# A change to a kernel

A Trainium2 kernel in raw Bass for eight cores. Each change is traced through the code before it is run; then its result is given, and at the end why.

## The inputs

From the reference program:

~~~python
kernel_name = 'mk_seq_postln_d1_jaxref_r4_085bc8'
~~~

The reference program's inputs, by name, type and shape, before any split over the cores:

~~~text
L0_attn_x: float32 [8, 1024, 256]
L0_attn_ln_gamma: float32 [256]
L0_attn_ln_beta: float32 [256]
L0_attn_Wq: float32 [256, 256]
L0_attn_bq: float32 [256]
L0_attn_Wk: float32 [256, 256]
L0_attn_bk: float32 [256]
L0_attn_Wv: float32 [256, 256]
L0_attn_bv: float32 [256]
L0_attn_Wo: float32 [256, 256]
L0_attn_bo: float32 [256]
L0_ffn_W_r: float32 [256, 256]
L0_ffn_W_k: float32 [256, 256]
L0_ffn_W_v: float32 [256, 256]
L0_ffn_mu_r: float32 [256]
L0_ffn_mu_k: float32 [256]
~~~

## The kernel

This version passes the check below. Parts that the changes do not touch are left out, as marked.

~~~python
from contextlib import ExitStack
# ... lines 2 to 8 stand in the diff
NCORES = 8
P = 128
L, D = 1024, 256
H, DH = 16, 16
HG = 4
NG = H // HG
NT = L // P
CH = 512
CT = CH // P
HALVES = L // CH
KC = D // P
PAIR = DH // 2
ROWS = PAIR * H
FEED = ((0, 2), (2, 4), (4, 6), (6, 7), (7, 8))
FEED_PLACE = ((0, 0), (1, 0), (0, 0), (1, 0), (1, 1))
BEFORE = {2: 0, 3: 1, 4: 1}
NE = len(FEED)
# ... lines 26 to 38 stand in the diff
GAMMA, BETA, BQ, BK, BV, MU_R, MU_K = range(len(VECTORS))
S1_BANKS, S2_BANKS, ACC, DENSE = (0, 1, 2), (3, 4, 5), 6, 7
N1, N2 = len(S1_BANKS), len(S2_BANKS)
STAGES = [(t0, t1, g) for t0, t1 in ((0, CT), (CT, CT + ET), (CT + ET, NT)) for g in range(NG)]
# ... lines 43 to 56 stand in the diff
    order = before[:1]
    for j in range(max(t0, t1 - t0)):
        order += diagonal[j:j + 1] + before[1 + j:2 + j]
    return [(j, max(0, j - t0) * P, j >= t0) for j in order]
ITEMS = [first_pass_items(t0, t1) for t0, t1, g in STAGES]
UNITS = [(n, *u) for n, (t0, t1, g) in enumerate(STAGES) for u in second_pass_units(t0, t1)]
WIDTH = [(STAGES[n][1] - STAGES[n][0]) * P - o for n, j, o, _ in UNITS]
# ... lines 64 to 70 stand in the diff
READY = [max(n for n, (t0, t1, g) in enumerate(STAGES) if t0 < FEED[e][1] <= t1) for e in range(NE)]
READ_BY = {"vproj": "vout", "oturn": "onorm", "aturn": "atT", "oproj": "y", "yturn": "y1T", "kproj": "relu", "rproj": "gate",
           "kv": "ff"}
def attention_order():
    steps, now = [], 30.0
    free = {"DVE": now, "ACT": now, "POOL": now, "SP": now}
    stacks = [[31.5 + 2.2 * g for g in range(NG)], [55 + 3 * g for g in range(NG)]]
    shifted, banks, opened = [1e9] * NS, {}, set()
    last_use = dict.fromkeys(range(1 + N1), 0.0)
    items = [(n, i) for n in range(NS) for i in range(len(ITEMS[n]))]
    item, entry, piece = 0, 0, 0
# ... lines 82 to 88 stand in the diff
    def cost(step):
        kind = step[0]
        return {"mturn": 0.1, "vproj": 0.9, "oturn": 0.45, "aturn": 0.45, "yturn": 0.45}.get(kind, 2.0)
    def feed_forward(e):
        half = (FEED[e][1] - FEED[e][0]) / ET
# ... lines 94 to 103 left out
    while item < len(items) or piece < len(PIECES) or chains or feed < NE:
# ... lines 105 to 118 left out
        chains = [c for c in chains if c[1]]
# ... lines 120 to 130 left out
        s1_open = len(s1_read) < N1 or s1_read[-N1] <= now
        n = items[item][0] if item < len(items) else 0
        if turns and s1_open:
            step = turns[0][1].pop(0)[0]
            steps.append(step)
# ... lines 136 to 149 stand in the diff
        elif piece < len(PIECES) and cut.get(PIECES[piece][0], 1e9) <= now:
            U, k = PIECES[piece]
# ... lines 152 to 154 left out
            if U == LAST_UNIT[UNITS[U][0]] and piece == LAST_PIECE[U] + 1:
                m = UNITS[U][0]
# ... lines 157 to 175 stand in the diff
            steps.append(step)
            now += cost(step)
# ... lines 178 to 184 left out
STEPS, DENSE_BANK = attention_order()
def slots(kinds, number):
    which = [s for s in STEPS if s[0] in kinds]
    return {s: (k % number, k // number) for k, s in enumerate(which)}
S1_SLOT = slots(("max", "mturn"), N1)
# ... lines 190 to 192 left out
    for step, b in DENSE_BANK.items():
# ... lines 194 to 196 left out
DENSE_SLOT = dense_slots()
def program(nc, x, vectors, wq, wk, wv, bo, wo, wr, wkk, wvv, cos, sin, out):
    ctx = ExitStack()
    with ctx:
        scope = [ctx]
        def sb(name, shape, dt=F32):
            return scope[-1].enter_context(nc.sbuf_tensor(name, shape, dt))
        def dram(name, shape, dt):
            return nc.dram_tensor(name, shape, dt, kind="Internal").ap()
        def sem(name):
# ... lines 207 to 235 stand in the diff
        NORM0, NORM1, NORM2 = 0, HALVES, HALVES + NE
        stats = sb("stats", [P, HALVES + 2 * NE, CT, 6])
# ... lines 238 to 249 left out
        late_q = sb("late_q", [P, 2, CH])
# ... lines 251 to 258 stand in the diff
        probs = sb("probs", [P, RING, HG, CH])
# ... lines 260 to 271 left out
        s_vectors, s_bo, s_ones = sem("vectors_loaded"), sem("bo_loaded"), sem("ones_rows_loaded")
        s_w = {n: sem(f"w_{n}_loaded") for n in weight}
        s_table = [sem(f"tables_loaded{u}") for u in range(HALVES)]
        s_written = [sem(f"parts_written{u}") for u in range(HALVES)]
        s_stack = [[sem(f"stack_loaded{u}{g}") for g in range(NG)] for u in range(HALVES)]
# ... lines 277 to 286 stand in the diff
        s_xn, s_turned, s_xnT = sem("x_normalised"), sem("x_turned"), sem("xnT_out")
        s_proj = {n: sem(f"{n}_projected") for n in "qk"}
        s_mul = {n: sem(f"{n}_products") for n in "qk"}
# ... lines 290 to 297 stand in the diff
        s2_filled = [sem(f"second_scores{s}") for s in range(N2)]
        s2_read = [sem(f"weights_made{s}") for s in range(N2)]
        s_highest, s_splitstep, s_split = sem("highest"), sem("max_split_steps"), sem("max_split")
        s_cut, s_pv = sem("diagonal_cut"), sem("values_summed")
        s_osum, s_orec, s_onorm = sem("sums_out"), sem("sums_reciprocal"), sem("attention_normalised")
# ... lines 303 to 318 left out
        def tokens(u):
            return slice(u * CH, (u + 1) * CH)
# ... lines 321 to 334 left out
        with nc.Block() as block:
            @block.sync
            def _(sp):
                def load_weight(n):
                    sp.dma_start(w_sb[n][:, :, :], weight[n].rearrange("(k p) n -> p k n", p=P)).then_inc(s_w[n], 16)
# ... lines 340 to 342 left out
                def load_tables(u):
# ... lines 344 to 371 stand in the diff
                load_weight("q")
                load_weight("o")
                sp.dma_start(bo_row[:, :], bo).then_inc(s_bo, 16)
                load_x(1)
                load_tables(0)
# ... lines 377 to 387 stand in the diff
                for step in STEPS:
# ... lines 389 to 393 left out
                    elif kind == "mwrite":
# ... lines 395 to 398 left out
                        sp.wait_ge(s1_read[slot], use + 1)
                        sp.dma_start(m_dram[n, 0:number], mturn[0:number, n % 2, :]).then_inc(s_mwrite[n], 16)
                    elif kind == "mload":
# ... lines 402 to 410 stand in the diff
                        sp.dma_start(out[step_tokens(e)].rearrange("(t p) d -> p t d", p=P), tiled(zo, e))\
                          .then_inc(s_out[e], 16)
                for e in range(NE):
                    sp.wait_ge(s_out[e], 16)
            @block.gpsimd
            def _(pool):
                constant = [0]
                def link(ins):
                    constant[0] += 1
                    ins.then_inc(s_const, 1)
                    pool.wait_ge(s_const, constant[0])
                variances = [0]
                def reciprocal_deviation(norm, i, tiles, moments, done):
# ... lines 424 to 427 left out
                        .then_inc(s_vare, 1)
# ... lines 429 to 471 stand in the diff
                    pool.tensor_tensor(dst[:, :, :], late_q[:, :, :],
                                       table[:, tokens(1)].unsqueeze(1).to_broadcast([P, 2, CH]), ALU.mult)\
# ... lines 474 to 487 stand in the diff
                    if kind == "cut":
                        U = step[1]
# ... lines 490 to 515 left out
            def _(dve):
# ... lines 517 to 535 left out
                def products(n, u, c):
# ... lines 537 to 542 left out
                    ins.then_inc(s_mul[n], 1)
                def rotate(n, u):
# ... lines 545 to 557 stand in the diff
                rotate("k", 0)
                dve.wait_ge(s_rot["k"], 2)
# ... lines 560 to 582 stand in the diff
                    ins.then_inc(s_splitstep, 1)
                    dve.wait_ge(s_splitstep, splits[0])
                for step in STEPS:
                    kind = step[0]
                    if kind == "max":
# ... lines 588 to 591 left out
                        bank = banks[S1_BANKS[slot]]
# ... lines 593 to 608 stand in the diff
                        m = HG * (t1 - t0)
                        for i in range(max(0, len(ITEMS[n]) - N1), len(ITEMS[n])):
                            slot, use = S1_SLOT["max", n, i]
                            dve.wait_ge(s1_read[slot], use + 1)
# ... lines 613 to 616 left out
                    elif kind == "split":
# ... lines 618 to 620 left out
                        if n:
# ... lines 622 to 634 stand in the diff
                        slot, use = S1_SLOT["mturn", n]
# ... lines 636 to 642 stand in the diff
                        t0, t1, g = STAGES[n]
# ... lines 644 to 713 left out
            def _(act):
                def turn_out(u):
                    for k in range(KC):
                        act.wait_ge(s_turned, KC * u + k + 1)
# ... lines 718 to 730 stand in the diff
                        act.wait_ge(*filled(("vproj", t)))
                        act.activation(v_pad[:, t, :, 0:DH], bank_of(("vproj", t))[:, 0:D].rearrange("p (h d) -> p h d", h=H),
# ... lines 733 to 760 stand in the diff
                        i = step[1]
                        U, heads = ENTRIES[i]
                        w = WIDTH[U]
# ... lines 764 to 770 stand in the diff
                        n = step[1]
# ... lines 772 to 809 left out
            def _(pe):
# ... lines 811 to 829 left out
                def rows_times(bank, src, w, tiles=ET):
# ... lines 831 to 834 left out
                    return ins
# ... lines 836 to 843 stand in the diff
                for k in range(KC):
                    pe.matmul(banks[S2_BANKS[2]][:, 0:D], col[:, BV, k:k + 1].to_broadcast([P, P]), w_sb["o"][:, k, :],
                              start=(k == 0), stop=False)
                pe.matmul(banks[S2_BANKS[2]][:, 0:D], ones_row[:, :], bo_row[:, :], start=False, stop=True)\
# ... lines 848 to 854 stand in the diff
                project("q", 1)
# ... lines 856 to 858 left out
                def opened(step):
                    b, use = DENSE_SLOT[step]
                    if use:
                        pe.wait_ge(dense_read[b], use)
                    elif b:
                        pe.wait_ge(s1_read[b - 1], S1_USES[b - 1])
# ... lines 865 to 896 stand in the diff
                        U, heads = ENTRIES[i]
# ... lines 898 to 915 stand in the diff
                        g = STAGES[n][2]
# ... lines 917 to 1023 left out
~~~

## The check

Each version is built for the chip and then run in the instruction-level simulator with its race detector on. The run must end, and the outputs must be finite and agree with the reference within bounds. A version can fail by a data race, a semaphore race, a deadlock, NaN or inf, wrong values, a read of memory that it has not written, or a refusal by the build. The simulator fills memory that was never written with NaN and refuses most reads of bytes that still belong to an earlier tile.

## Change 1, to the kernel above

~~~diff
--- before.py
+++ after.py
@@ -2,7 +2,8 @@
 import concourse.bass as bass
 from concourse import mybir
 F32 = mybir.dt.float32
-BF16 = mybir.dt.bfloat16
+F16 = mybir.dt.float16
+I32 = mybir.dt.int32
 ALU = mybir.AluOpType
 ACT = mybir.ActivationFunctionType
 AX = mybir.AxisListType
@@ -26,13 +27,18 @@
 ET = max(t1 - t0 for t0, t1 in FEED)
 ST = ET * P
 EPS = 1e-5
-LOWEST = -3.0e38
-QPART = (0, 1, 2, 0, 1, 0)
-KPART = (0, 0, 0, 1, 1, 2)
+QPART = (0, 0, 1)
+KPART = (0, 1, 0)
 SLOTS = len(QPART)
-QRUNS = ((0, 3), (3, 2), (5, 1))
 STACK = SLOTS * DH
-SHIFT = 3
+SHIFT = 2
+HALF = P // 2
+PAIRS = H // 2
+GP = HG // 2
+MSCALE = 2.0 ** -14
+MASKED, SELECT = -65504.0, 32768.0
+TINY = 1e-30
+EXPONENT_MASK = 0x7F800000
 VW = 32
 RING = 4
 VECTORS = ("gamma", "beta", "bq", "bk", "bv", "mu_r", "mu_k")
@@ -43,14 +49,15 @@
 NS = len(STAGES)
 WARM = 36
 def packed(w):
-    n = max(1, min(HG, CH // w))
-    return [tuple(range(h, h + n)) for h in range(0, HG, n)]
+    if w <= CH // 2:
+        return [((0, 2), (1, 3))]
+    return [((0,), (1,)), ((2,), (3,))]
 def first_pass_items(t0, t1):
     out = []
     for t in range(t0, t1):
         for half in range(t // CT + 1):
             w = CH if half < t // CT else (t % CT + 1) * P
-            out += [(t, half, heads, w, half == t // CT) for heads in packed(w)]
+            out += [(t, half, heads, w, half == t // CT) for both in packed(w) for heads in both]
     return out
 def second_pass_units(t0, t1):
     before, diagonal = list(range(t0)), list(range(t0, t1))
@@ -64,7 +71,7 @@
 FIRST_UNIT = [min(U for U, u in enumerate(UNITS) if u[0] == n) for n in range(NS)]
 LAST_UNIT = [max(U for U, u in enumerate(UNITS) if u[0] == n) for n in range(NS)]
 DIAGONAL = [U for U, u in enumerate(UNITS) if u[3]]
-ENTRIES = [(U, heads) for U in range(len(UNITS)) for heads in packed(WIDTH[U])]
+ENTRIES = [(U, heads) for U in range(len(UNITS)) for both in packed(WIDTH[U]) for heads in both]
 LAST_ENTRY = [max(i for i, e in enumerate(ENTRIES) if e[0] == U) for U in range(len(UNITS))]
 PIECES = [(U, k) for U in range(len(UNITS)) for k in range(2 if WIDTH[U] > CH // 2 else 1)]
 LAST_PIECE = [max(i for i, p in enumerate(PIECES) if p[0] == U) for U in range(len(UNITS))]
@@ -82,7 +89,7 @@
     s1_read, s2_read, cut = [], [], {}
     normed, feed, ahead = [1e9] * NS, 0, set()
     chains = [[time, [(("write", n, 1, p), "SP", 0.6)]] for n, p, time in
-              (("k", 0, 31), ("q", 0, 36), ("k", 1, 38), ("k", 2, 40), ("q", 1, 47), ("q", 2, 48))]
+              (("k", 0, 31), ("k", 1, 33), ("q", 0, 36), ("q", 1, 40))]
     chains += [[now, [step for t in range(NT) for step in ((("vproj", t), "PE"), (("vout", t), "ACT", 0.3))]]]
     chains += [[60 + 8 * e, [(("x2", e), "POOL", 1.2 * (FEED[e][1] - FEED[e][0]))]] for e in range(NE)]
     chains += [[48 + 3 * g, [(("stack", 1, g), "SP", 2.0)]] for g in range(NG)]
@@ -136,14 +143,15 @@
             now += 0.1
             turns[0][0] = now + 0.15
             s1_read.append(now + 0.4)
-        elif item < len(items) and s1_open and all(stacks[u][STAGES[n][2]] <= now for u in range(STAGES[n][0] // CT + 1)):
-            _, i = items[item]
-            t, half, heads, w, _ = ITEMS[n][i]
-            steps.append(("max", n, i))
-            now += len(heads) * w / 2300
-            free["DVE"] = max(free["DVE"], now + 0.1) + len(heads) * (w / 960 + 0.075)
-            s1_read.append(free["DVE"] + 0.05)
-            item += 1
+        elif (item < len(items) and (len(s1_read) < N1 - 1 or s1_read[1 - N1] <= now)
+              and all(stacks[u][STAGES[n][2]] <= now for u in range(STAGES[n][0] // CT + 1))):
+            for _, i in items[item:item + 2]:
+                t, half, heads, w, _ = ITEMS[n][i]
+                steps.append(("max", n, i))
+                now += len(heads) * w / 4000
+                free["DVE"] = max(free["DVE"], now + 0.1) + len(heads) * w / 960 + 0.08
+                s1_read.append(free["DVE"] + 0.05)
+            item += 2
             if i == len(ITEMS[n]) - 1:
                 chains.append([free["DVE"], [(("highest", n), "DVE", 0.1), (("split", n), "DVE", 0.5), (("mturn", n), "PE"),
                                              (("mrow", n), "DVE", 0.2), (("mwrite", n), "SP", 0.3), (("mload", n), "SP", 0.3)]])
@@ -157,19 +165,19 @@
                 chains.append([now, [(("osum", m), "ACT", 0.5), (("oturn", m), "PE"), (("onorm", m), "DVE", 0.5)]])
                 if m + 1 < NS:
                     cut.update({V: max(cut[V], now + 0.7) for V in cut if V == FIRST_UNIT[m + 1]})
-        elif (entry < len(ENTRIES) and (len(s2_read) < N2 or s2_read[-N2] <= now)
+        elif (entry < len(ENTRIES) and (len(s2_read) < N2 - 1 or s2_read[1 - N2] <= now)
               and shifted[UNITS[ENTRIES[entry][0]][0]] <= now
               and (ENTRIES[entry][0] < RING or LAST_PIECE[ENTRIES[entry][0] - RING] < piece)):
-            U, heads = ENTRIES[entry]
-            steps.append(("weights", entry))
-            now += len(heads) * WIDTH[U] / 2300
-            free["ACT"] = max(free["ACT"], now + 0.1) + len(heads) * WIDTH[U] / 1200 + 0.06
-            s2_read.append(free["ACT"] + 0.05)
-            if entry == LAST_ENTRY[U]:
-                cut[U] = 1e9 if U in DIAGONAL else free["ACT"] + 0.1
-                if U in DIAGONAL:
-                    chains.append([free["ACT"], [(("cut", U), "POOL", 0.6)]])
-            entry += 1
+            for U, heads in ENTRIES[entry:entry + 2]:
+                steps.append(("weights", entry))
+                now += len(heads) * WIDTH[U] / 4600
+                free["ACT"] = max(free["ACT"], now + 0.1) + len(heads) * WIDTH[U] / 1200 + 0.1
+                s2_read.append(free["ACT"] + 0.05)
+                if entry == LAST_ENTRY[U]:
+                    cut[U] = 1e9 if U in DIAGONAL else free["ACT"] + 0.1
+                    if U in DIAGONAL:
+                        chains.append([free["ACT"], [(("cut", U), "POOL", 0.6)]])
+                entry += 1
         elif fills:
             step = fills[0][1].pop(0)[0]
             ahead.discard(step)
@@ -207,29 +215,39 @@
             return ctx.enter_context(nc.semaphore(name))
         banks = [ctx.enter_context(nc.psum_tensor(f"bank{i}", [P, CH], F32)) for i in range(8)]
         dense_bank = [banks[DENSE]] + [banks[b] for b in S1_BANKS]
-        q_dram = dram("q_parts", [HALVES, 3, 2, ROWS, CH], BF16)
-        k_dram = dram("k_parts", [HALVES, SLOTS, 2, ROWS, CH], BF16)
-        m_dram = dram("max_rows", [NS, SHIFT * HG * CT, P], BF16)
+        q_dram = dram("q_parts", [HALVES, SLOTS, 2, ROWS, CH], F16)
+        k_dram = dram("k_parts", [HALVES, SLOTS, 2, ROWS, CH], F16)
+        m_dram = dram("max_rows", [NS, SHIFT * HG * CT, P], F16)
         ident = sb("ident", [P, P])
-        ident16 = sb("ident16", [P, P], BF16)
-        causal = sb("causal", [P, CH], BF16)
+        ident16 = sb("ident16", [P, P], F16)
+        mask = sb("mask", [P, 2, 2, P], F16)
+        ones_square = sb("ones_square", [P, P])
         weight = {"k": wk, "q": wq, "v": wv, "o": wo, "kk": wkk, "r": wr, "vv": wvv}
         w_sb = {n: sb(f"w_{n}", [P, KC, D]) for n in weight}
         col = sb("col", [P, len(VECTORS), KC])
         bo_row = sb("bo_row", [1, D])
         bias = sb("bias", [P, D])
         ones_row = sb("ones_row", [1, P])
-        ones16 = sb("ones16", [SHIFT, CH], BF16)
+        ones16 = sb("ones16", [SHIFT, CH], F16)
         x_sb = sb("x_sb", [P, NT, D])
-        q_st = sb("q_stack", [P, H, L], BF16)
-        k_st = sb("k_stack", [P, H, L], BF16)
+        q_st = sb("q_stack", [P, PAIRS, L], F16)
+        k_st = sb("k_stack", [P, PAIRS, L], F16)
         v_pad = sb("v_padded", [P, NT, H, VW])
-        junk = sb("junk", [P, N1, CH], BF16)
+        squares = sb("squares", [P, D])
+        row_sum = sb("row_sum", [P, 2, KC])
+        col_square = sb("col_square", [P, 4, KC])
+        g_square = sb("g_square", [P, KC])
+        bound_part = sb("bound_part", [P, 2, 2 * KC + 1])
+        bound = sb("bound", [P, 2])
+        quarter = sb("quarter", [P, 2])
+        root = sb("root", [P, 2])
+        ratio = sb("ratio", [P, 1])
+        scale = sb("scale", [P, 2])
+        bq_scaled = sb("bq_scaled", [P, KC])
         mx = sb("mx", [P, 2, 2, HG * CT])
         mhigh = sb("mhigh", [P, 2, HG * CT])
-        mrest = sb("mrest", [P, HG * CT])
-        mparts = sb("mparts", [P, SHIFT * HG * CT], BF16)
-        mturn = sb("mturn", [SHIFT * HG * CT, 2, P], BF16)
+        mparts = sb("mparts", [P, SHIFT * HG * CT], F16)
+        mturn = sb("mturn", [SHIFT * HG * CT, 2, P], F16)
         osum = sb("osum", [P, 2, CH])
         orec = sb("orec", [P, NS, CT * HG])
         y1T = sb("y1T", [P, KC, L + 1])
@@ -251,8 +269,8 @@
         late_mulc = sb("late_mulc", [P, 2, CH])
         late_muls = sb("late_muls", [P, 2, CH])
         rot = {n: sb(f"rot_{n}", [P, 2, CH]) for n in "qk"}
-        rest = {n: sb(f"rest_{n}", [P, 2, CH]) for n in "qk"}
-        parts = {n: sb(f"parts_{n}", [P, HALVES, 3, 2, CH], BF16) for n in "qk"}
+        late_k = sb("late_k", [P, 2, CH])
+        parts = {n: sb(f"parts_{n}", [P, HALVES, 2, 2, CH], F16) for n in "qk"}
         scope.pop().close()
         scope.append(ExitStack())
         ctx.callback(scope[-1].close)
@@ -277,10 +295,15 @@
         s_mwrite = [sem(f"max_rows_written{n}") for n in range(NS)]
         s_mload = [sem(f"max_rows_loaded{n}") for n in range(NS)]
         s_out = [sem(f"out_written{e}") for e in range(NE)]
-        WRITTEN = 16 * 3 * 3
-        STACKED = 16 * (len(QRUNS) + 1)
-        s_const, s_ident, s_causal, s_vones = sem("constant_steps"), sem("ident_set"), sem("causal_set"), sem("v_ones_set")
-        s_onesrow, s_exponent, s_scaled, s_zero = sem("ones_set"), sem("exponent_set"), sem("q_weights_scaled"), sem("zero_set")
+        WRITTEN = 16 * 2 * 2 * 2
+        STACKED = 16 * 2 * 2
+        MLOADED = 16 * 2
+        s_const, s_ident, s_mask, s_vones = sem("constant_steps"), sem("ident_set"), sem("mask_set"), sem("v_ones_set")
+        s_onesrow, s_exponent, s_zero = sem("ones_set"), sem("exponent_set"), sem("zero_set")
+        s_maskcopy = sem("mask_copied")
+        s_squares, s_boundpart, s_boundsum = sem("weights_squared"), sem("bound_parts"), sem("bound_summed")
+        s_bound, s_root, s_scalestep, s_scale = sem("bound_out"), sem("bound_roots"), sem("scale_steps"), sem("scales")
+        s_bqscaled = sem("q_bias_scaled")
         s_bias, s_biasout, s_doubled, s_x2 = sem("bias_summed"), sem("bias_out"), sem("x_doubled"), sem("x2_made")
         s_stats, s_mv0, s_mv1, s_mv2 = sem("stats"), sem("mean_var0"), sem("mean_var1"), sem("mean_var2")
         s_vare, s_rdev0, s_rdev1, s_rdev2 = sem("var_eps"), sem("rdev0"), sem("rdev1"), sem("rdev2")
@@ -290,8 +313,7 @@
         s_late, s_latemul = sem("late_q_out"), sem("late_q_products")
         s_rot = {n: sem(f"{n}_rotated") for n in "qk"}
         s_high = {n: sem(f"{n}_high") for n in "qk"}
-        s_rest = {n: sem(f"{n}_rest") for n in "qk"}
-        s_middle = {n: sem(f"{n}_middle") for n in "qk"}
+        s_latek = sem("late_k_scaled")
         s_low = {n: sem(f"{n}_low") for n in "qk"}
         s1_filled = [sem(f"first_scores{s}") for s in range(N1)]
         s1_read = [sem(f"first_scores_read{s}") for s in range(N1)]
@@ -344,28 +366,24 @@
                     sp.dma_start(cos_sb[:, tokens(u)], cos[:, tokens(u)]).then_inc(s_table[u], 16)
                     sp.dma_start(sin_sb[:, tokens(u)], sin[:, tokens(u)]).then_inc(s_table[u], 16)
                 def write_part(n, u, part):
-                    made = (s_high, s_middle, s_low)[part][n]
-                    if n == "q":
-                        sp.wait_ge(made, 2 * u + 2)
-                        sp.dma_start(q_dram[u, part].rearrange("c p t -> p c t"), parts["q"][:, u, part])\
+                    made = (s_high, s_low)[part][n]
+                    kept, which = (q_dram, QPART) if n == "q" else (k_dram, KPART)
+                    held = [s for s in range(SLOTS) if which[s] == part]
+                    step = held[1] - held[0] if len(held) > 1 else 1
+                    for c in range(2):
+                        sp.wait_ge(made, 2 * u + c + 1)
+                        sp.dma_start(kept[u, held[0]:held[-1] + 1:step, c].rearrange("s p t -> p s t"),
+                                     parts[n][:, u, part, c].unsqueeze(1).to_broadcast([P, len(held), CH]))\
                           .then_inc(s_written[u], 16)
-                    else:
-                        s0, number = KPART.index(part), KPART.count(part)
-                        for c in range(2):
-                            sp.wait_ge(made, 2 * u + c + 1)
-                            sp.dma_start(k_dram[u, s0:s0 + number, c].rearrange("s p t -> p s t"),
-                                         parts["k"][:, u, part, c].unsqueeze(1).to_broadcast([P, number, CH]))\
-                              .then_inc(s_written[u], 16)
                 def load_stacks(u, g):
-                    heads = slice(g * HG, (g + 1) * HG)
+                    pairs = slice(g * GP, (g + 1) * GP)
                     sp.wait_ge(s_written[u], WRITTEN)
-                    sp.dma_start(k_st[0:STACK, heads, tokens(u)],
-                                 k_dram[u].rearrange("s c (r h) t -> (s c r) h t", h=H)[:, heads, :])\
-                      .then_inc(s_stack[u][g], 16)
-                    for s0, number in QRUNS:
-                        sp.dma_start(q_st[s0 * DH:(s0 + number) * DH, heads, tokens(u)],
-                                     q_dram[u, 0:number].rearrange("s c (r h) t -> (s c r) h t", h=H)[:, heads, :])\
-                          .then_inc(s_stack[u][g], 16)
+                    for odd in range(2):
+                        rows_of = slice(odd * HALF, odd * HALF + STACK)
+                        for stack, kept in ((k_st, k_dram), (q_st, q_dram)):
+                            sp.dma_start(stack[rows_of, pairs, tokens(u)],
+                                         kept[u].rearrange("s c (r h o) t -> o (s c r) h t", h=PAIRS, o=2)[odd, :, pairs, :])\
+                              .then_inc(s_stack[u][g], 16)
                 load_x(0)
                 sp.dma_start(col[:, :, :].rearrange("p n k -> p (n k)"), vectors).then_inc(s_vectors, 16)
                 load_weight("k")
@@ -377,11 +395,14 @@
                 load_weight("v")
                 load_tables(1)
                 sp.wait_ge(s_onesrow, 1)
-                sp.dma_start(k_st[STACK:STACK + SHIFT].rearrange("s h (u t) -> s (h u) t", t=CH),
-                             ones16[:, :].unsqueeze(1).to_broadcast([SHIFT, H * HALVES, CH])).then_inc(s_ones, 16)
+                for odd in range(2):
+                    sp.dma_start(k_st[odd * HALF + STACK:odd * HALF + STACK + SHIFT].rearrange("s h (u t) -> s (h u) t", t=CH),
+                                 ones16[:, :].unsqueeze(1).to_broadcast([SHIFT, PAIRS * HALVES, CH])).then_inc(s_ones, 16)
+                sp.wait_ge(s_mask, 2)
+                sp.dma_start(mask[HALF:P], mask[0:HALF]).then_inc(s_maskcopy, 16)
                 for n in ("kk", "r", "vv"):
                     load_weight(n)
-                for n, part in (("k", 0), ("k", 1), ("q", 0), ("k", 2), ("q", 1), ("q", 2)):
+                for n, part in (("k", 0), ("k", 1), ("q", 0), ("q", 1)):
                     write_part(n, 0, part)
                 for g in range(NG):
                     load_stacks(0, g)
@@ -402,9 +423,11 @@
                         n = step[1]
                         t0, t1, g = STAGES[n]
                         sp.wait_ge(s_mwrite[n], 16)
-                        sp.dma_start(q_st[STACK:STACK + SHIFT, g * HG:(g + 1) * HG, t0 * P:t1 * P],
-                                     m_dram[n, 0:SHIFT * HG * (t1 - t0)]
-                                     .rearrange("(s h t) n -> s h (t n)", s=SHIFT, h=HG)).then_inc(s_mload[n], 16)
+                        for odd in range(2):
+                            sp.dma_start(q_st[odd * HALF + STACK:odd * HALF + STACK + SHIFT, g * GP:(g + 1) * GP, t0 * P:t1 * P],
+                                         m_dram[n, 0:SHIFT * HG * (t1 - t0)]
+                                         .rearrange("(s h o t) n -> o s h (t n)", s=SHIFT, h=GP, o=2)[odd])\
+                              .then_inc(s_mload[n], 16)
                     elif kind == "out":
                         e = step[1]
                         sp.wait_ge(s_zo, e + 1)
@@ -429,43 +452,48 @@
                     pool.wait_ge(s_vare, variances[0])
                     pool.tensor_tensor(rdev[:, n, 0:tiles], vare[:, n, 0:tiles], exponent[:, 0:tiles], ALU.pow)\
                         .then_inc(done, 1)
-                def rest_part(n, u):
+                def low_part(n, u):
+                    scaled = late_k if n == "k" else rot["q"]
                     for c in range(2):
                         pool.wait_ge(s_high[n], 2 * u + c + 1)
-                        if u:
-                            pool.wait_ge(s_middle[n], 2 * (u - 1) + c + 1)
-                            pool.wait_ge(s_low[n], 2 * (u - 1) + c + 1)
-                        pool.tensor_tensor(rest[n][:, c, :], rot[n][:, c, :], parts[n][:, u, 0, c], ALU.subtract)\
-                            .then_inc(s_rest[n], 1)
-                def low_part(n, u):
-                    for c in range(2):
-                        pool.wait_ge(s_middle[n], 2 * u + c + 1)
-                        pool.wait_ge(s_rest[n], 2 * u + c + 1)
-                        pool.tensor_tensor(parts[n][:, u, 2, c], rest[n][:, c, :], parts[n][:, u, 1, c], ALU.subtract)\
+                        pool.tensor_tensor(parts[n][:, u, 1, c], scaled[:, c, :], parts[n][:, u, 0, c], ALU.subtract)\
                             .then_inc(s_low[n], 1)
                 pool.memset(exponent[:, :], -0.5).then_inc(s_exponent, 1)
                 link(pool.memset(ident[:, :], 0.0))
                 pool.affine_select(out=ident[:, :], in_=ident[:, :], compare_op=ALU.not_equal, fill=1.0,
                                    base=0, pattern=[[-1, P]], channel_multiplier=1).then_inc(s_ident, 1)
                 pool.memset(ones_row[:, :], 1.0)
-                pool.memset(ones16[:, :], 1.0).then_inc(s_onesrow, 1)
+                pool.memset(ones16[:, :], 1.0 / MSCALE).then_inc(s_onesrow, 1)
+                pool.memset(ones_square[:, :], 1.0)
+                pool.memset(quarter[:, 0:1], -0.25)
+                pool.memset(quarter[:, 1:2], 0.25)
+                link(pool.memset(bound_part[:, :, 2 * KC:], TINY))
                 pool.wait_ge(s_exponent, 1)
                 reciprocal_deviation(NORM0, 0, CT, s_mv0, s_rdev0)
-                pool.wait_ge(s_w["q"], 16)
                 pool.wait_ge(s_vectors, 16)
-                pool.tensor_scalar(col[:, BQ, :], col[:, BQ, :], DH ** -0.5, 1.0, ALU.mult, ALU.mult)
-                pool.tensor_scalar(w_sb["q"][:, :, :], w_sb["q"][:, :, :], DH ** -0.5, 1.0, ALU.mult, ALU.mult)\
-                    .then_inc(s_scaled, 1)
+                link(pool.tensor_tensor(col_square[:, :, :], col[:, 0:4, :], col[:, 0:4, :], ALU.mult))
+                link(pool.tensor_tensor(g_square[:, :], col_square[:, GAMMA, :], col_square[:, BETA, :], ALU.add))
+                pool.tensor_scalar(bound_part[:, :, KC:2 * KC], col_square[:, BQ:BK + 1, :], 1.0, 1.0, ALU.mult, ALU.mult)
+                pool.wait_ge(s_squares, 2 * KC)
+                for n in range(2):
+                    link(pool.tensor_tensor(bound_part[:, n, 0:KC], row_sum[:, n, :], g_square[:, :], ALU.mult))
+                pool.tensor_scalar(bound_part[:, :, 0:KC], bound_part[:, :, 0:KC], float(D), 1.0, ALU.mult, ALU.mult)\
+                    .then_inc(s_boundpart, 1)
+                pool.wait_ge(s_bound, 1)
+                pool.tensor_tensor(root[:, :], bound[:, :], quarter[:, :], ALU.pow).then_inc(s_root, 1)
                 reciprocal_deviation(NORM0, 1, CT, s_mv0, s_rdev0)
+                pool.wait_ge(s_scale, 1)
+                pool.tensor_tensor(bq_scaled[:, :], col[:, BQ, :], scale[:, 0:1].to_broadcast([P, KC]), ALU.mult)\
+                    .then_inc(s_bqscaled, 1)
+                link(pool.memset(mask[0:HALF], 0.0))
+                pool.affine_select(out=mask[0:HALF, 0], in_=mask[0:HALF, 0], compare_op=ALU.not_equal, fill=SELECT,
+                                   base=0, pattern=[[HALF, 2], [-1, P]], channel_multiplier=1).then_inc(s_mask, 1)
+                pool.affine_select(out=mask[0:HALF, 1], in_=mask[0:HALF, 1], compare_op=ALU.is_ge, fill=MASKED,
+                                   base=0, pattern=[[HALF, 2], [-1, P]], channel_multiplier=1).then_inc(s_mask, 1)
                 pool.memset(v_pad[:, :, :, DH:], 1.0).then_inc(s_vones, 1)
                 pool.wait_ge(s_ident, 1)
                 link(pool.tensor_copy(ident16[:, :], ident[:, :]))
-                link(pool.memset(causal[:, :], 0.0))
-                pool.affine_select(out=causal[:, CH - P:], in_=causal[:, CH - P:], compare_op=ALU.is_ge,
-                                   fill=LOWEST, base=0, pattern=[[-1, P]], channel_multiplier=1).then_inc(s_causal, 1)
                 pool.memset(y1T[:, :, 0:1], 0.0).then_inc(s_zero, 1)
-                rest_part("k", 0)
-                low_part("k", 0)
                 pool.wait_ge(s_late, 2)
                 pool.wait_ge(s_table[1], 32)
                 for table, dst in ((cos_sb, late_mulc), (sin_sb, late_muls)):
@@ -474,14 +502,12 @@
                         .then_inc(s_latemul, 1)
                 pool.wait_ge(s_latemul, 2)
                 pool.wait_ge(s_high["q"], 2)
-                pool.wait_ge(s_rest["q"], 2)
+                pool.wait_ge(s_low["q"], 2)
                 pool.tensor_tensor(rot["q"][:, 0, :], late_mulc[:, 0, :], late_muls[:, 1, :], ALU.subtract)\
                     .then_inc(s_rot["q"], 1)
                 pool.tensor_tensor(rot["q"][:, 1, :], late_muls[:, 0, :], late_mulc[:, 1, :], ALU.add)\
                     .then_inc(s_rot["q"], 1)
-                rest_part("k", 1)
                 low_part("k", 1)
-                rest_part("q", 1)
                 low_part("q", 1)
                 for step in STEPS:
                     kind = step[0]
@@ -545,13 +571,39 @@
                     dve.wait_ge(s_mul[n], 2 * u + 2)
                     dve.tensor_tensor(rot[n][:, 0, :], mulc[:, 0, :], muls[:, 1, :], ALU.subtract).then_inc(s_rot[n], 1)
                     dve.tensor_tensor(rot[n][:, 1, :], muls[:, 0, :], mulc[:, 1, :], ALU.add).then_inc(s_rot[n], 1)
+                def low_part(n):
+                    sigma = scale[:, 0:1] if n == "q" else scale[:, 1:2]
+                    for c in range(2):
+                        dve.wait_ge(s_rot[n], c + 1)
+                        dve.wait_ge(s_high[n], c + 1)
+                        dve.scalar_tensor_tensor(out=parts[n][:, 0, 1, c], in0=rot[n][:, c, :], scalar=sigma,
+                                                 in1=parts[n][:, 0, 0, c], op0=ALU.mult, op1=ALU.subtract)\
+                           .then_inc(s_low[n], 1)
+                def sum_bounds():
+                    dve.wait_ge(s_boundsum, 1)
+                    dve.tensor_reduce(bound[:, :], banks[S2_BANKS[2]][:, 0:2 * (2 * KC + 1)].rearrange("p (n j) -> p n j", n=2),
+                                      AX.X, ALU.add).then_inc(s_bound, 1)
+                def finish_scales():
+                    dve.wait_ge(s_root, 1)
+                    dve.scalar_tensor_tensor(out=ratio[:, :], in0=root[:, 0:1], scalar=DH ** -0.25, in1=root[:, 1:2],
+                                             op0=ALU.mult, op1=ALU.mult).then_inc(s_scalestep, 1)
+                    dve.wait_ge(s_scalestep, 1)
+                    dve.tensor_scalar(scale[:, 0:1].bitcast(I32), ratio[:, :].bitcast(I32), EXPONENT_MASK, None,
+                                      ALU.bitwise_and).then_inc(s_scalestep, 1)
+                    dve.wait_ge(s_scalestep, 2)
+                    dve.reciprocal(ratio[:, :], scale[:, 0:1]).then_inc(s_scalestep, 1)
+                    dve.wait_ge(s_scalestep, 3)
+                    dve.tensor_scalar(scale[:, 1:2], ratio[:, :], DH ** -0.5, 1.0, ALU.mult, ALU.mult).then_inc(s_scale, 1)
                 for u in range(HALVES):
                     src = x_sb[:, u * CT:(u + 1) * CT]
                     dve.wait_ge(s_x[u], 16)
                     moments(NORM0, u, src, CT, s_mv0)
                     if u:
+                        finish_scales()
                         dve.wait_ge(s_turned, KC * u)
                     normalise(NORM0, u, src, xn, CT, s_mv0, s_rdev0, s_xn)
+                    if not u:
+                        sum_bounds()
                 dve.wait_ge(s_table[0], 32)
                 products("k", 0, 0)
                 products("k", 0, 1)
@@ -560,23 +612,13 @@
                 products("q", 0, 0)
                 products("q", 0, 1)
                 rotate("q", 0)
-                for c in range(2):
-                    dve.wait_ge(s_rot["q"], c + 1)
-                    dve.wait_ge(s_high["q"], c + 1)
-                    dve.tensor_tensor(rest["q"][:, c, :], rot["q"][:, c, :], parts["q"][:, 0, 0, c], ALU.subtract)\
-                       .then_inc(s_rest["q"], 1)
-                for c in range(2):
-                    dve.wait_ge(s_middle["q"], c + 1)
-                    dve.wait_ge(s_rest["q"], c + 1)
-                    dve.tensor_tensor(parts["q"][:, 0, 2, c], rest["q"][:, c, :], parts["q"][:, 0, 1, c], ALU.subtract)\
-                       .then_inc(s_low["q"], 1)
+                low_part("k")
+                low_part("q")
                 dve.wait_ge(s_table[1], 32)
                 products("k", 1, 0)
                 products("k", 1, 1)
                 dve.wait_ge(s_high["k"], 2)
-                dve.wait_ge(s_rest["k"], 2)
                 rotate("k", 1)
-                dve.wait_ge(s_causal, 1)
                 splits = [0]
                 def split_link(ins):
                     splits[0] += 1
@@ -593,16 +635,11 @@
                         dve.wait_ge(s1_filled[slot], use + 1)
                         if i == 0 and n >= 2:
                             dve.wait_ge(s_highest, n - 1)
-                        for k, h in enumerate(heads):
-                            at = h * (t1 - t0) + t - t0
-                            dst = mx[:, n % 2, half, at:at + 1]
-                            scores = bank[:, k * w:(k + 1) * w]
-                            if diagonal:
-                                ins = dve.tensor_tensor_reduce(junk[:, slot, k * w:(k + 1) * w], scores, causal[:, CH - w:],
-                                                               1.0, LOWEST, ALU.add, ALU.max, dst)
-                            else:
-                                ins = dve.tensor_reduce(dst, scores, AX.X, ALU.max)
-                        ins.then_inc(s1_read[slot], 1)
+                        tiles, number = t1 - t0, len(heads)
+                        at = heads[0] * tiles + t - t0
+                        dve.tensor_reduce(mx[:, n % 2, half, at:at + 2 * tiles * (number - 1) + 1:2 * tiles],
+                                          bank[:, 0:number * w].rearrange("p (h w) -> p h w", h=number), AX.X, ALU.max)\
+                           .then_inc(s1_read[slot], 1)
                     elif kind == "highest":
                         n = step[1]
                         t0, t1, g = STAGES[n]
@@ -622,13 +659,9 @@
                             slot, use = S1_SLOT["mturn", n - 1]
                             dve.wait_ge(s1_filled[slot], use + 1)
                         highest = mhigh[:, n % 2, 0:m]
-                        split_link(dve.tensor_scalar(mparts[:, 0:m], highest, -1.0, 1.0, ALU.mult, ALU.mult))
-                        dve.scalar_tensor_tensor(out=mrest[:, 0:m], in0=highest, scalar=-1.0, in1=mparts[:, 0:m],
-                                                 op0=ALU.mult, op1=ALU.subtract)
-                        split_link(dve.scalar_tensor_tensor(out=mparts[:, m:2 * m], in0=highest, scalar=-1.0,
-                                                            in1=mparts[:, 0:m], op0=ALU.mult, op1=ALU.subtract))
-                        dve.tensor_tensor(mparts[:, 2 * m:3 * m], mrest[:, 0:m], mparts[:, m:2 * m], ALU.subtract)\
-                           .then_inc(s_split, 1)
+                        split_link(dve.tensor_scalar(mparts[:, 0:m], highest, -MSCALE, 1.0, ALU.mult, ALU.mult))
+                        dve.scalar_tensor_tensor(out=mparts[:, m:2 * m], in0=highest, scalar=-MSCALE, in1=mparts[:, 0:m],
+                                                 op0=ALU.mult, op1=ALU.subtract).then_inc(s_split, 1)
                     elif kind == "mrow":
                         n = step[1]
                         number = SHIFT * HG * (STAGES[n][1] - STAGES[n][0])
@@ -636,7 +669,7 @@
                         dve.wait_ge(s1_filled[slot], use + 1)
                         if n >= 2:
                             dve.wait_ge(s_mwrite[n - 2], 16)
-                        dve.tensor_copy(mturn[0:number, n % 2, :], banks[S1_BANKS[slot]][0:number, 0:P // 2].bitcast(BF16))\
+                        dve.tensor_copy(mturn[0:number, n % 2, :], banks[S1_BANKS[slot]][0:number, 0:P // 2].bitcast(F16))\
                            .then_inc(s1_read[slot], 1)
                     elif kind == "onorm":
                         n = step[1]
@@ -718,13 +751,11 @@
                         act.activation(xnT[:, u, k, :], banks[(ACC, DENSE)[k]][:, :], ACT.Identity,
                                        bias=col[:, BETA, k:k + 1], scale=col[:, GAMMA, k:k + 1]).then_inc(s_xnT, 1)
                 def high(n, u):
+                    sigma = 1.0 if (n, u) == ("q", 1) else scale[:, 0:1] if n == "q" else scale[:, 1:2]
+                    act.wait_ge(s_scale, 1)
                     for c in range(2):
                         act.wait_ge(s_rot[n], 2 * u + c + 1)
-                        act.activation(parts[n][:, u, 0, c], rot[n][:, c, :], ACT.Identity).then_inc(s_high[n], 1)
-                def middle(n, u):
-                    for c in range(2):
-                        act.wait_ge(s_rest[n], 2 * u + c + 1)
-                        act.activation(parts[n][:, u, 1, c], rest[n][:, c, :], ACT.Identity).then_inc(s_middle[n], 1)
+                        act.activation(parts[n][:, u, 0, c], rot[n][:, c, :], ACT.Identity, scale=sigma).then_inc(s_high[n], 1)
                 def values_out(tiles):
                     act.wait_ge(s_vones, 1)
                     for t in tiles:
@@ -733,28 +764,32 @@
                                        ACT.Identity).then_inc(dense_read[DENSE_SLOT["vproj", t][0]], 1)
                 act.wait_ge(s_exponent, 1)
                 act.activation(warm[:, :], exponent[:, 0:1], ACT.Exp)
+                for n, name in enumerate("qk"):
+                    act.wait_ge(s_w[name], 16)
+                    for k in range(KC):
+                        if n or k:
+                            act.wait_ge(s_squares, n * KC + k)
+                        act.activation(squares[:, :], w_sb[name][:, k, :], ACT.Square, accum_out=row_sum[:, n, k:k + 1])\
+                           .then_inc(s_squares, 1)
                 act.wait_ge(s_vectors, 16)
                 turn_out(0)
                 act.wait_ge(s_bias, 1)
                 act.activation(bias[:, :], banks[S2_BANKS[2]][:, 0:D], ACT.Identity).then_inc(s_biasout, 1)
                 high("k", 0)
                 turn_out(1)
-                middle("k", 0)
                 high("q", 0)
-                middle("q", 0)
-                act.wait_ge(s_scaled, 1)
+                act.wait_ge(s_bqscaled, 1)
                 for c in range(2):
                     act.wait_ge(s_proj["q"], 2 + c + 1)
-                    act.activation(late_q[:, c, :], banks[S2_BANKS[c]][:, :], ACT.Identity, bias=col[:, BQ, c:c + 1])\
-                       .then_inc(s_late, 1)
+                    act.activation(late_q[:, c, :], banks[S2_BANKS[c]][:, :], ACT.Identity, bias=bq_scaled[:, c:c + 1],
+                                   scale=scale[:, 0:1]).then_inc(s_late, 1)
+                for c in range(2):
+                    act.wait_ge(s_rot["k"], 2 + c + 1)
+                    act.activation(late_k[:, c, :], rot["k"][:, c, :], ACT.Identity, scale=scale[:, 1:2]).then_inc(s_latek, 1)
                 high("k", 1)
-                values_out(range(0, 1))
-                values_out(range(1, 3))
+                values_out(range(0, 3))
                 high("q", 1)
-                values_out(range(3, 5))
-                middle("k", 1)
-                values_out(range(5, 8))
-                middle("q", 1)
+                values_out(range(3, 8))
                 for step in STEPS:
                     kind = step[0]
                     if kind == "weights":
@@ -764,7 +799,7 @@
                         act.wait_ge(s2_filled[i % N2], i // N2 + 1)
                         if U >= RING:
                             act.wait_ge(s_pv, LAST_PIECE[U - RING] + 1)
-                        act.activation(probs[:, U % RING, heads[0]:heads[-1] + 1, 0:w],
+                        act.activation(probs[:, U % RING, heads[0]:heads[-1] + 1:2, 0:w],
                                        banks[S2_BANKS[i % N2]][:, 0:w * len(heads)]
                                        .rearrange("p (h t) -> p h t", h=len(heads)), ACT.Exp).then_inc(s2_read[i % N2], 1)
                     elif kind == "osum":
@@ -836,8 +871,12 @@
                 pe.wait_ge(s_ident, 1)
                 for _ in range(WARM):
                     pe.transpose(banks[S2_BANKS[2]][:, 0:P], ident[:, :], ident[:, :])
+                pe.wait_ge(s_boundpart, 1)
+                pe.matmul(banks[S2_BANKS[2]][:, 0:2 * (2 * KC + 1)], ones_square[:, :],
+                          bound_part[:, :, :].rearrange("p n j -> p (n j)"), start=True, stop=True).then_inc(s_boundsum, 1)
                 turn(0)
                 pe.wait_ge(s_w["o"], 16)
+                pe.wait_ge(s_bound, 1)
                 pe.wait_ge(s_bo, 16)
                 pe.wait_ge(s_vectors, 16)
                 pe.wait_ge(s_onesrow, 1)
@@ -848,7 +887,7 @@
                   .then_inc(s_bias, 1)
                 pe.wait_ge(s_w["k"], 16)
                 project("k", 0)
-                pe.wait_ge(s_scaled, 1)
+                pe.wait_ge(s_w["q"], 16)
                 project("q", 0)
                 turn(1)
                 project("k", 1)
@@ -865,32 +904,55 @@
                     return dense_bank[b]
                 def fill_done(step):
                     return dense_filled[DENSE_SLOT[step][0]]
-                stacks = set()
+                stacks, masked = set(), []
                 for step in STEPS:
                     kind = step[0]
                     if kind == "max":
                         n, i = step[1:]
-                        t, half, heads, w, _ = ITEMS[n][i]
+                        if i % 2:
+                            continue
+                        t, half, _, w, diagonal = ITEMS[n][i]
                         g = STAGES[n][2]
-                        slot, use = S1_SLOT[step]
                         for u in range(t // CT + 1):
                             if (u, g) not in stacks:
                                 stacks.add((u, g))
                                 pe.wait_ge(s_stack[u][g], STACKED)
-                        if use:
-                            pe.wait_ge(s1_read[slot], use)
-                        for k, h in enumerate(heads):
-                            ins = pe.matmul(banks[S1_BANKS[slot]][:, k * w:(k + 1) * w],
-                                            q_st[0:STACK, g * HG + h, t * P:(t + 1) * P],
-                                            k_st[0:STACK, g * HG + h, half * CH:half * CH + w], start=True, stop=True)
-                        ins.then_inc(s1_filled[slot], 1)
+                        if diagonal and not masked:
+                            masked.append(True)
+                            pe.wait_ge(s_mask, 2)
+                            pe.wait_ge(s_maskcopy, 16)
+                        both = []
+                        for odd in range(2):
+                            slot, use = S1_SLOT["max", n, i + odd]
+                            both.append((odd * HALF, slot, ITEMS[n][i + odd][2]))
+                            if use:
+                                pe.wait_ge(s1_read[slot], use)
+                        number = len(both[0][2])
+                        for k in range(number):
+                            for base, slot, heads in both:
+                                pair = g * GP + heads[k] // 2
+                                ins = pe.matmul(banks[S1_BANKS[slot]][:, k * w:(k + 1) * w],
+                                                q_st[base:base + STACK, pair, t * P:(t + 1) * P],
+                                                k_st[base:base + STACK, pair, half * CH:half * CH + w],
+                                                start=(k == 0), stop=(not diagonal), skip_group_check=True)
+                                if k == number - 1 and not diagonal:
+                                    ins.then_inc(s1_filled[slot], 1)
+                        for j in range(2 if diagonal else 0):
+                            for base, slot, heads in both:
+                                area = banks[S1_BANKS[slot]][:, 0:number * w].rearrange("p (h w) -> p h w", h=number)
+                                ins = pe.matmul(area[:, :, w - P + j * HALF:w], mask[base:base + HALF, 0, j, :],
+                                                mask[base:base + HALF, 1, j, j * HALF:].unsqueeze(1)
+                                                .to_broadcast([HALF, number, P - j * HALF]),
+                                                start=False, stop=(j == 1), skip_group_check=True)
+                                if j:
+                                    ins.then_inc(s1_filled[slot], 1)
                     elif kind == "mturn":
                         n = step[1]
                         number = SHIFT * HG * (STAGES[n][1] - STAGES[n][0])
                         slot, use = S1_SLOT[step]
                         pe.wait_ge(s_split, n + 1)
                         pe.wait_ge(s1_read[slot], use)
-                        pe.transpose(banks[S1_BANKS[slot]][0:number, 0:P // 2].bitcast(BF16), mparts[:, 0:number],
+                        pe.transpose(banks[S1_BANKS[slot]][0:number, 0:P // 2].bitcast(F16), mparts[:, 0:number],
                                      ident16[:, :]).then_inc(s1_filled[slot], 1)
                     elif kind == "weights":
                         i = step[1]
@@ -898,18 +960,25 @@
                         n, j, o, _ = UNITS[U]
                         t0, t1, g = STAGES[n]
                         w = WIDTH[U]
+                        if i % 2:
+                            continue
                         if U == FIRST_UNIT[n]:
-                            pe.wait_ge(s_mload[n], 16)
+                            pe.wait_ge(s_mload[n], MLOADED)
                         if i == 0:
-                            pe.wait_ge(s_ones, 16)
+                            pe.wait_ge(s_ones, 32)
                             pe.wait_ge(s_late, 2)
-                        if i >= N2:
-                            pe.wait_ge(s2_read[i % N2], i // N2)
-                        for k, h in enumerate(heads):
-                            ins = pe.matmul(banks[S2_BANKS[i % N2]][:, k * w:(k + 1) * w],
-                                            k_st[0:STACK + SHIFT, g * HG + h, j * P:(j + 1) * P],
-                                            q_st[0:STACK + SHIFT, g * HG + h, t0 * P + o:t1 * P], start=True, stop=True)
-                        ins.then_inc(s2_filled[i % N2], 1)
+                        for e in (i, i + 1):
+                            if e >= N2:
+                                pe.wait_ge(s2_read[e % N2], e // N2)
+                        for k in range(len(heads)):
+                            for odd in range(2):
+                                bank = banks[S2_BANKS[(i + odd) % N2]]
+                                base, pair = odd * HALF, g * GP + heads[k] // 2
+                                ins = pe.matmul(bank[:, k * w:(k + 1) * w],
+                                                k_st[base:base + STACK + SHIFT, pair, j * P:(j + 1) * P],
+                                                q_st[base:base + STACK + SHIFT, pair, t0 * P + o:t1 * P], start=True, stop=True)
+                                if k == len(heads) - 1:
+                                    ins.then_inc(s2_filled[(i + odd) % N2], 1)
                     elif kind == "pv":
                         U, part = step[1:]
                         n, j, o, diagonal = UNITS[U]
~~~

### Trace

1. Hunks in order.
- Constants: F16 and I32; QPART (0,0,1), KPART (0,1,0), STACK 48, SHIFT 2, HALF 64, mask and scale constants.
- `packed`: same-parity heads, entries in pairs; the scheduler issues `max` and `weights` in pairs and has four write steps.
- Buffers: fp16 stacks of 8 pairs, `mask`, bound and scale tiles, `late_k`; `rest`, `causal`, `junk` and `mrest` go.
- Semaphores: WRITTEN 128, STACKED 64, MLOADED 32, plus scale semaphores.
- SP: part writes, two-half stacks, ones, mask copy, row loads.
- Pool: bounds, root, mask, `low_part`.
- DVE: bounds, scales, low parts, strided max, two-part split.
- ACT: squares, scaled `high`, `late_k`.
- PE: bound matmul in bank 5, paired row tiles, mask matmuls.

2. Do the DRAM layouts agree? K part 0 goes to slots 0 and 2 through `0:3:2`, part 1 to slot 1; Q part 0 to slots 0,1 and part 1 to slot 2. The products are hi·hi, hi·lo, lo·hi. Each u gets 2 tensors × 2 parts × 2 c = 8 DMAs, 128 counts. In `(r h o)`, h=8 and o=2 make head 2h+o; (s c r) is 3·2·8 = 48 rows. Four stack DMAs give 64. The SBUF destinations step partitions only in dim 0. Ones and row loads give 32 each, as waited.

3. Early phase: can it stick? ACT waits for the q weights and squares four slices, `s_squares` 1 to 4. Pool, after `reciprocal_deviation(NORM0, 0...)`, waits for 4 and raises `s_boundpart`. PE needs that before `turn(0)`. DVE has finished moments 0 and runs normalise 0, needing only Pool's `rdev0`, then `sum_bounds`. Pool takes `s_bound`, makes `root`, then wants DVE moments 1, which follow `sum_bounds`. DVE `finish_scales` wants `s_root`, already issued before that wait. Pool then gets `s_scale` and builds the mask. SP waits for `s_mask` only after x(1), both tables and the q, o, v weights are issued. No cycle.

4. Bank 5: WARM transposes and the bound matmul are on PE; DVE reads ten columns; `pe.wait_ge(s_bound, 1)` precedes the bias matmuls. `turn(0)` output goes to the banks that `turn_out` reads, ACC and DENSE. `ones_square` is written by Pool before the instruction carrying `s_boundpart`. The TINY columns are written and linked. All ten columns have writers.

5. Scale arithmetic: `ratio` is bound_q^-0.25 · bound_k^0.25 · 16^-0.25; the mask keeps the exponent, so scale 0 is a power of two and scale 1 is 0.25 divided by it. The AND runs on int32 views, where the Trainium skill says VectorE bit operations pass raw bits; 0x7F800000 is also exact as fp32. Each dependent step waits on `s_scalestep`. DVE `low_part` reads `scale` without its own wait on `s_scale`, but waits for `s_high`, raised by ACT after `act.wait_ge(s_scale, 1)`. Late q gets `bq_scaled` and scale once, and `high("q",1)` uses 1.0: no double scaling.

6. Shared counters: could `s_low["k"]` be met by either engine? DVE raises it to 2, then raises `s_rot["k"]` for u=1; ACT `high("k",1)` follows, and Pool waits for `s_high["k"]` 3. For q, Pool waits for `s_low["q"]` 2 before its own rotation. Each is ordered. `late_k` precedes `high("k",1)` on ACT, a strict FIFO.

7. Mask. Selector j holds 32768 where p+64j equals the query; the other half holds -65504 where key > p+64j. j=0 covers queries 0–63 over 128 keys; j=1 covers queries 64–127, keys 64–127. At w=256 and number 2, columns 128:256 then 192:256 per head. Bank flags: only k=0 has `start`; k=1 finds bits clear and overwrites; masks then add. Both use the same 64-row half, and the other half writes another bank, so the row-tile collision the Trainium skill warns of is avoided. Partitions 64–127 are covered by `s_maskcopy`.

8. Paired slots. First pair: slots 0,1; the next: 2,0, the second waiting for one read of slot 0. Could PE wait on a `mrow` later in DVE order? After a turn at T, its row is due at T+0.25. The following pair moves now to about T+0.23, and another needs its first max read estimate, past T+0.6. The row is due before then, though the emission lines are left out. For weights, unit sizes are 2 or 4 entries, so a pair stays in one unit; `s2_read[1 - N2]` covers the second of the pair. The last entry is odd, filled by its even partner.

9. Max writing: heads (1,3), tiles 4, t=1 gives positions 5 and 13 of 16; a single head gives one element. Row maxima times 2^-14 lose bits in fp16 subnormals, about 2^-11 after rescaling, but the shift is common to a row and cancels in normalisation. The ones are 16384, exact.

10. Space falls: two stacks each drop 16 KiB; new tiles are small. `probs`, however, reuses the closed scope. Formerly ACT's `middle("q",1)` made it wait for Pool's reads of `rot["q"]`; now ACT may pass `high("q",1)` while Pool reads that tile. Does `probs` cover it? The tiles ahead of `late_q` are left out. Known tail members are `late_q`, `late_mulc`, `late_muls` at 4 KiB each before `rot`; `probs` is 4·4·512·4 = 32 KiB. Whether they meet is not shown. Tiles filled after a stage's values are ordered behind Pool by its diagonal cut, which follows `low_part("q", 1)` on Pool.

11. Counts, layouts, accumulation and the early chain close. The riskiest new accesses are the paired row tiles, closed by both `s1_read` waits and separate banks; the residual doubt is the scope reuse of step 10, a data race if the hidden offsets overlap. No printed line shows that they do, so the forecast is a pass with moderate confidence.

Verdict before the run: it passes the check (chance of passing: 69 in 100).

### Result

The version passed the check. It also gave the right result on a Trainium2 chip.

## Why change 1 passed

A near version deadlocked:

~~~text
DeadlockException: Deadlock detected!
simulate(): machine quiescent with 20 timeline(s) still parked — deadlock:
  core 0 I-1296: parked on SemWait { wait: SyncWait { sync_type: semaphore, id: 169, ant_name: Some("bias_summed"), wait_mode: sem_ge_imm, wait_value: Some(1), wait_reg: None }, receive_overhead_ns: 8 }
  core 0 I-1963: parked on SemWait { wait: SyncWait { sync_type: semaphore, id: 164, ant_name: Some("bound_out"), wait_mode: sem_ge_imm, wait_value: Some(1), wait_reg: None }, receive_overhead_ns: 12 }
[cut]
~~~

From that version to this one:

~~~diff
--- before.py
+++ after.py
@@ -580,8 +580,9 @@
                                                  in1=parts[n][:, 0, 0, c], op0=ALU.mult, op1=ALU.subtract)\
                            .then_inc(s_low[n], 1)
-                def scales():
+                def sum_bounds():
                     dve.wait_ge(s_boundsum, 1)
                     dve.tensor_reduce(bound[:, :], banks[S2_BANKS[2]][:, 0:2 * (2 * KC + 1)].rearrange("p (n j) -> p n j", n=2),
                                       AX.X, ALU.add).then_inc(s_bound, 1)
+                def finish_scales():
                     dve.wait_ge(s_root, 1)
                     dve.scalar_tensor_tensor(out=ratio[:, :], in0=root[:, 0:1], scalar=DH ** -0.25, in1=root[:, 1:2],
@@ -599,7 +600,9 @@
                     moments(NORM0, u, src, CT, s_mv0)
                     if u:
+                        finish_scales()
                         dve.wait_ge(s_turned, KC * u)
                     normalise(NORM0, u, src, xn, CT, s_mv0, s_rdev0, s_xn)
-                scales()
+                    if not u:
+                        sum_bounds()
                 dve.wait_ge(s_table[0], 32)
                 products("k", 0, 0)
~~~

The place most easily broken is the exchange between Vector and Pool over the bounds. Pool runs `pool.wait_ge(s_bound, 1)`, then makes `root`, and only afterwards calls `reciprocal_deviation(NORM0, 1, CT, s_mv0, s_rdev0)`. Vector's second `normalise` is passed `s_rdev0`; its body is left out, so its wait on that value is likely. This version calls `sum_bounds()` under `if not u:`, right after the first `normalise`, so `s_bound` rises before Vector can need the second deviation. `finish_scales()` waits for `s_root`, which Pool raises before asking for the second moments, so its place after `moments` closes no cycle.

The near version kept both halves in `scales()` after the loop. Vector's second `normalise` then came before the reduction that raises `bound_out`, while Pool held the second deviation behind that same semaphore. The message shows an instruction parked on `bound_out` (likely Pool or TensorE, since both wait for it) and another on `bias_summed` (likely ScalarE, whose bias is summed by TensorE after `pe.wait_ge(s_bound, 1)`). Only the placement of the two halves differs. The deciding rule comes from the code: each engine's stream runs its waits in program order, so no increment may sit behind a wait that depends on it.

The trace in hindsight. The forecast was right, and step 3 decided it: it walked the Vector, Pool and TensorE waits in order and found no cycle, the exact point where the near version stuck. Step 8 is false in one number: "moves now to about T+0.23" holds only for two heads at w=128. From T+0.1, the pair ends near T+0.36 at w=256 or 512 and near T+0.29 at w=384. Its conclusion survives, because the first max read estimate is at least T+0.66. That step also rested on left-out emission lines. Step 10's doubt, `probs` over the closed scope, is settled for the simulated schedule, where the detector reported no race; the hidden offsets are still not shown.

To carry over. When a computed constant is inserted between engines that already exchange normalisation values, list each engine's waits in program order and check that the new increment is issued before any wait that depends, through another engine, on it. Splitting the new work at its cross-engine wait is where to look.
